# A change to a kernel

A Trainium2 kernel in raw Bass. Each change is traced through the code before it is run; then its result is given, and at the end why.

## The inputs

The reference program's inputs, by name, type and shape:

~~~text
L0_attn_hidden_states: float32 [8, 256, 256]
L0_attn_in_proj_w: float32 [4640, 256]
L0_attn_z_bias: float32 [256]
L0_attn_conv_w: float32 [4352, 4]
L0_attn_conv_b: float32 [4352]
L0_attn_D: float32 [32]
L0_attn_out_proj_w: float32 [256, 256]
L0_attn_norm1_w: float32 [256]
L0_attn_norm2_w: float32 [256]
L0_attn_gate_w: float32 [1024, 256]
L0_attn_up_w: float32 [1024, 256]
L0_attn_down_w: float32 [256, 1024]
L0_ffn_W: float32 [256, 256]
L0_ffn_gate_w: float32 [8, 256]
L0_ffn_A: float32 [8, 16, 256]
L0_ffn_B: float32 [8, 256, 16]
L1_attn_Wq: float32 [256, 256]
L1_attn_bq: float32 [256]
L1_attn_Wk: float32 [256, 256]
L1_attn_bk: float32 [256]
L1_attn_Wv: float32 [256, 256]
L1_attn_bv: float32 [256]
L1_attn_Wo: float32 [256, 256]
L1_attn_bo: float32 [256]
L1_ffn_router_w: float32 [64, 256]
L1_ffn_router_bias: float32 [64]
L1_ffn_gate_w: float32 [64, 64, 256]
L1_ffn_up_w: float32 [64, 64, 256]
L1_ffn_down_w: float32 [64, 256, 64]
L1_ffn_sh_gate_w: float32 [2, 256, 256]
L1_ffn_sh_up_w: float32 [2, 256, 256]
L1_ffn_sh_down_w: float32 [2, 256, 256]
~~~

## The kernel

This version passes the check below. Parts that the changes do not touch are left out, as marked.

~~~python
from contextlib import ExitStack
import concourse.bass as bass
from concourse import mybir
ALU = mybir.AluOpType
ACT = mybir.ActivationFunctionType
AX = mybir.AxisListType
F32 = mybir.dt.float32
BF16 = mybir.dt.bfloat16
U32 = mybir.dt.uint32
P = 128
D = 256
DC = D // P
SEQ = 256
TOKENS = 8 * SEQ
GROUP = 512
ROUNDS = TOKENS // GROUP
TILES = GROUP // P
SEQS = GROUP // SEQ
EPS = 1e-5
HEADS = 32
STATE = 64
HEADDIM = D // HEADS
TAPS = 4
PAIRS = HEADS // 2
# ... lines 25 to 30 stand in the diff
LW = D + EXPERTS0 + EXPERTS0 * RANK
AHEADS = 16
DK = D // AHEADS
APAIRS = SEQS * AHEADS // 2
# ... lines 35 to 41 left out
class BankPlan:
    def __init__(self, banks, full, drained):
        self.banks, self.full_sems, self.drained_sems = banks, full, drained
        self.place, self.count, self.bank_of = {}, [0] * len(banks), {}
        self.base = [0] * len(banks)
# ... lines 47 to 56 left out
    def before(self, key, r):
        b, n = self.place[key, r]
        return self.drained_sems[b], self.base[b] + n + 1
    def full(self, key, r):
        b, n = self.place[key, r]
        return self.full_sems[b], self.base[b] + n + 1
    def drained(self, key, r):
        b, n = self.place[key, r]
        return self.drained_sems[b], self.base[b] + n + 2
# ... lines 66 to 71 left out
        self.sem, self.per = sem, per
    def at(self, r, n):
        return r * self.per + n
def sandwich(nc, A, out):
    with ExitStack() as ctx:
        def sb(name, shape, dt=F32):
            return ctx.enter_context(nc.sbuf_tensor(name, shape, dt))
# ... lines 79 to 84 left out
        def signal(name, per):
            return Signal(sem(name), per)
# ... lines 87 to 93 left out
        cum_dram = nc.dram_tensor("cum_dram", (HEADS, SEQS, TRI), F32, kind="Internal").ap()
        x3_dram = nc.dram_tensor("x3_dram", (TOKENS, D), F32, kind="Internal").ap()
        sh_dram = nc.dram_tensor("sh_dram", (TOKENS, D), F32, kind="Internal").ap()
        ident = sb("ident", [P, P])
# ... lines 98 to 103 stand in the diff
        iota = sb("iota", [P, P])
        half = sb("half", [P, TILES])
        parity = sb("parity", [P, 8])
# ... lines 107 to 146 left out
        xc = sb("xc", [P, DC, GROUP])
# ... lines 148 to 151 left out
        dec = sb("dec", [P, 6, TRI])
        turned_p = sb("turned_p", [P, 4, TRI])
        prT = [turned_p[:, 2 * i:2 * i + 2, :] for i in range(2)] + [dec[:, 2 * i:2 * i + 2, :] for i in range(3)] \
            + [hf[:, 6:8, :].rearrange("p f n -> p (f n)")[:, 0:2 * TRI].rearrange("p (i l) -> p i l", i=2)]
        sc = [turned_p[:, 2 * i:2 * i + 2, :] for i in range(2)] \
            + [x.rearrange("p t d -> p (t d)")[:, 0:2 * TRI].rearrange("p (e l) -> p e l", e=2)
               for x in (u[:, :, :], h1[:, :, :])]
        sp_a = hf[0:HEADS, 6, :]
        sp_b = hf[0:HEADS, 7, :]
        cumP = hf[0:HEADS, 5, :]
        crow = [x.rearrange("p a b -> p (a b)")[:, 0:2 * TRI].rearrange("p (e l) -> p e l", e=2)
                for x in (hf[:, 6:8, :], dec[:, 4:6, :], tmp[:, :, :], x1[:, :, :])]
        CROWS = len(crow)
        cum_tok = sb("cum_tok", [P, TILES, HEADS])
        sg = xc
        last_product = yg[:, 1, :].rearrange("p (b l) -> p b l", b=SEQS)[:, :, TAPS - 1:SEQ]
# ... lines 168 to 208 left out
        before = sb("before", [P, TILES + 1, E1], BF16)
# ... lines 210 to 213 left out
        steps = [(p, b) for p in range(PAIRS - 2) for b in range(SEQS)] \
            + [(p, b) for b in range(SEQS) for p in (PAIRS - 2, PAIRS - 1)]
        step_of = {pb: g for g, pb in enumerate(steps)}
        uses = [(p, b, e) for p, b in steps for e in range(2)]
        LAST = ROUNDS - 1
        SHARED = [(0, 0), (1, 0), (0, 1), (1, 1)]
        def ffn_steps(r):
            if r == 0:
                return [("G", "U", f) for f in range(FF // P)]
            keys = []
# ... lines 224 to 227 left out
            return keys
        plan = BankPlan(banks, full, drained)
        for j in range(2):
            plan.use(("T", "mix", j), 6 + j, -1)
        for r in range(ROUNDS):
# ... lines 233 to 237 left out
            plan.use("cumT", 7, r)
# ... lines 239 to 246 left out
            for c in range(DC):
                plan.use(("XT", c), 2 + c, r)
# ... lines 249 to 251 left out
            for g, (p, b) in enumerate(steps):
# ... lines 253 to 317 left out
        ALL = slice(0, TILES)
        H = [slice(0, 2), slice(2, 4)]
        POWERS = [H[0], H[1]] + 3 * [H[0], H[0], H[1], H[1]]
        consts_in = sem("consts_in")
# ... lines 322 to 339 left out
        exp_dt = signal("exp_dt", 1)
        cum_ready = signal("cum_ready", 1)
        cum_out = sem("cum_out")
        crow_in = [sem(f"crow_in{i}") for i in range(CROWS)]
        tap3 = signal("tap3", PAIRS - 3)
        conv_sum = signal("conv_sum", PAIRS - 3)
        decayed = signal("decayed", 64)
        masked = signal("masked", 64)
        y_added = signal("y_added", 64)
        yg_ready = signal("yg_ready", 1 + SEQS)
        sumsq = signal("sumsq", TILES)
        hw_ready = signal("hw_ready", 2)
        lora_top = signal("lora_top", 2)
        lora_exp = signal("lora_exp", 2)
        lora_added = signal("lora_added", TILES)
# ... lines 355 to 392 left out
        shx = [piece.rearrange("p (a d) -> p a d", a=2)
               for home in (dec[:, :, :], turned_p[:, :, :], xc[:, :, :], sz[:, :, :], yg[:, :, :], w_sgu[:, :, :])
# ... lines 395 to 398 left out
        tail.base = plan.count
# ... lines 400 to 406 left out
        sums.base = [n + m for n, m in zip(tail.base, tail.count)]
# ... lines 408 to 424 left out
        def load_experts(sp, p):
            for g in (2 * p, 2 * p + 1):
                sp.dma_start(egu[g], A["w_egu"][:, :, g * EG:(g + 1) * EG, :]).then_inc(e_in[p], 16)
                rows = slice(g % 2 * F1, g % 2 * F1 + F1)
# ... lines 429 to 446 left out
        def tail_tensor(pe):
            def turn(p):
# ... lines 449 to 451 left out
                for i in range(2):
                    for k in range(DC):
                        o = (i * DC + k) * P
                        mm = pe.transpose(tail[("XG", p)][:, o:o + P], xg[2 * p + i][:, k * P:(k + 1) * P],
                                          ident[:, :])
                mm.then_inc(tail.fills(("XG", p)), 1)
            def gate_up(p):
# ... lines 459 to 461 left out
                for i in range(2):
                    for e in range(EG):
                        rows = slice(CAP * e, CAP * (e + 1))
# ... lines 465 to 468 left out
            def turn_hidden(p):
                pe.wait_ge(*tail.drained(("GU", p), 0))
                pe.wait_ge(*tail.before(("HT", p), 0))
                pe.transpose(tail[("HT", p)][:, 0:P], eh[p % 2], ident[:, :]).then_inc(tail.fills(("HT", p)), 1)
# ... lines 473 to 504 left out
        def tail_scalar(act):
# ... lines 506 to 524 left out
            def diagonals(i):
                if i >= 2:
                    act.wait_ge(*sums.full(("SUM", i - 2), 0))
                for k in range(TOPK):
                    w = wts[:, i // TILES, i % TILES * TOPK + k:i % TILES * TOPK + k + 1]
                    ins = act.activation(diag[i % 2][:, k, :], ident[:, :], ACT.Copy, scale=w)
# ... lines 531 to 570 left out
        def tail_vector(dve, shared_gate, routed_chosen_logits, routed_top, routed_weights):
            def result_rows():
                steps = [0]
                def step(ins):
                    steps[0] += 1
                    ins.then_inc(table_chain, 1)
                    dve.wait_ge(table_chain, steps[0])
                step(dve.scalar_tensor_tensor(row_f[:, :], table[:, 0, :], 64.0, table[:, 1, :], ALU.mult, ALU.add))
# ... lines 579 to 581 left out
                dve.scalar_tensor_tensor(yidx[:, :], row_f[:, :], -float(TOPK), empty[:, :], ALU.add, ALU.add)\
# ... lines 583 to 611 left out
            def finish(i):
# ... lines 613 to 617 left out
                dve.tensor_tensor(ot[i % 4], shx[i][:, 1, :], a, ALU.add).then_inc(out_ready.sem, 1)
            for i in range(TOKENS // P):
# ... lines 620 to 622 left out
                dve.tensor_tensor(acc[s], sums[("SUM", i)][:, 0:D], shx[i][:, 0, :], ALU.add)\
# ... lines 624 to 628 left out
                dve.tensor_scalar(ve[:, s:s + 1], mv[:, s, 1:2], EPS, None, ALU.add).then_inc(var2.sem, 1)
# ... lines 630 to 635 left out
        def tok(r, n=GROUP, o=0):
            return slice(r * GROUP + o, r * GROUP + o + n)
        @block.sync
        def _(sp):
            for b in drained:
                sp.sem_inc(b, 1)
# ... lines 642 to 648 stand in the diff
                              (chan[:, :, :], "chan"), (conv_w[:, :, :], "conv_w"), (conv_b[:, :], "conv_b")):
                sp.dma_start(dst, A[name]).then_inc(consts_in, 16)
            edges = [0] + [2 * D + HEADS + 2 * P * n for n in (*PROJ_PAIRS, PAIRS)]
# ... lines 652 to 655 left out
            def load_weights(g):
# ... lines 657 to 668 left out
                if g == 11:
                    sp.dma_start(att_rows[:, :, :], A["att_rows"].broadcast_to([P, 2, D])).then_inc(w_sem["att"], 16)
                    sp.dma_start(w_rt[:, :, :], A["w_rt"]).then_inc(w_sem["moe"], 16)
                    sp.dma_start(rt_bias[:, :], A["rt_bias"].broadcast_to([P, E1])).then_inc(w_sem["moe"], 16)
# ... lines 673 to 678 left out
            def broadcast_rows(r):
                sp.wait_ge(cum_ready.sem, cum_ready.at(r, 1))
                settle(sp)
                by_seq = cumP[:, :].rearrange("h (b l) -> h b l", b=SEQS)
                sp.dma_start(cum_dram[:, :, 0:SEQ], by_seq).then_inc(cum_out, 16)
                sp.dma_start(cum_dram[:, :, SEQ:TRI], by_seq[:, :, P:SEQ]).then_inc(cum_out, 16)
# ... lines 685 to 689 left out
                for g in range(2 * PAIRS):
                    p, b = steps[g]
# ... lines 692 to 699 left out
                    sp.dma_start(crow[g % CROWS], cum_dram[h:h + 5:4, b, :].unsqueeze(0)
                                 .broadcast_to([P, 2, TRI])).then_inc(crow_in[g % CROWS], 16)
# ... lines 702 to 759 left out
        def transposes(pe, stage, n, src, j, r):
# ... lines 761 to 766 left out
            for c in range(DC):
                for i in range(2):
                    mm = pe.transpose(plan.of(key, r)[:, c * HALF + i * P:c * HALF + (i + 1) * P],
                                      src[:, 2 * j + i, c * P:(c + 1) * P], ident[:, :])
# ... lines 771 to 777 left out
        def first_linears(pe, stage, parts, r, turned_round):
            for j in range(2):
                pe.wait_ge(*plan.drained(("T", stage, j), turned_round))
                tokens = slice(j * HALF, (j + 1) * HALF)
# ... lines 782 to 790 left out
        def on_diagonal(bank):
            return bank[:, :].rearrange("p (b n) -> p b n", n=P)[:, 0:3:2, :]
        def x_block(t, q, hq):
            return x_pad[:, t, q * P + 32 * hq:q * P + 32 * (hq + 1)]
        def of_pair(k):
            b, c, e = k // 8, k // 4 % 2, k // 2 % 2
            return b, c, e, [(8 * c + 2 * g + e, slice(32 * g, 32 * g + 32)) for g in (2 * (k % 2), 2 * (k % 2) + 1)]
        def pair_banks(key):
            return both_cb[plan.bank_of[key] // 2 - 1]
        def diagonals_apart(x):
# ... lines 801 to 807 stand in the diff
            for n in range(16):
                pe.matmul(plan.of(("T", "mix", 0), -1)[:, :], zeros_bf[:, 0:P], zeros_bf[:, :], start=True, stop=True)
# ... lines 810 to 815 stand in the diff
                pe.wait_ge(*plan.before(key, d))
                for i in range(2):
                    t = 2 * j + i
                    for k in range(DC):
# ... lines 820 to 864 left out
            x_cols = [slice(D + c * P, D + (c + 1) * P) for c in range(DC)]
            dt_cols = slice(2 * D, 2 * D + HEADS)
# ... lines 867 to 869 left out
            for r in range(ROUNDS):
                def project_bc(p, w):
                    o = 2 * D + HEADS + (2 * p + w) * P
                    linear(pe, ("BC", p, w), w_in, slice(o, o + P), r)
                pe.wait_ge(w_proj[1], 16)
                for w in range(2):
                    project_bc(0, w)
                pe.wait_ge(cum_ready.sem, cum_ready.at(r, 1))
# ... lines 878 to 885 stand in the diff
                if r > 0:
                    transposes(pe, "moe", 4, xf, 1, r - 1)
                for w in range(2):
                    project_bc(1, w)
                for c in range(DC):
# ... lines 891 to 898 stand in the diff
                    p, b, e = uses[n]
                    rows = slice(e * STATE, (e + 1) * STATE)
# ... lines 901 to 909 stand in the diff
                    for i in range(2):
                        for n in ns:
                            p, b, e = uses[n]
# ... lines 913 to 915 left out
                            o = b * SEQ
                            if i == 0:
                                pe.matmul(y[:, o:o + SEQ], x_block(2 * b, q, hq), s[:, 0:SEQ],
                                          start=False, stop=False, skip_group_check=True)
                            else:
                                pe.matmul(y[:, o + P:o + SEQ], x_block(2 * b + 1, q, hq),
                                          s[:, SEQ:TRI], start=False, stop=True,
                                          skip_group_check=True).then_inc(y_added.sem, 1)
# ... lines 924 to 931 stand in the diff
                        if p < PAIRS - 1:
                            pe.wait_ge(*plan.drained(("BC", p, w), r))
                            if w == 1 and p >= 2:
# ... lines 935 to 945 left out
                    else:
                        b = p - (PAIRS - 2)
                        for i in range(2):
# ... lines 949 to 953 left out
                            if b == 1 and i == 0:
                                add_y(*steps[g - 1])
# ... lines 956 to 974 left out
                add_y(*steps[-1])
# ... lines 976 to 985 left out
                first_linears(pe, "ffn", [(("G", 0), w_gu, slice(0, P)), (("U", 0), w_gu, slice(FF, FF + P))],
                              r, r)
                for gk, uk, f in ffn_steps(r)[1:]:
# ... lines 989 to 992 left out
                    else:
                        linear(pe, ("G", f), w_gu, slice(f * P, (f + 1) * P), r)
                        linear(pe, ("U", f), w_gu, slice(FF + f * P, FF + (f + 1) * P), r)
# ... lines 996 to 1020 left out
                for j in range(2):
                    pe.wait_ge(hw_ready.sem, hw_ready.at(r, j + 1))
                    pe.wait_ge(*plan.before(("LT", j), r))
                    for i in range(2):
                        mm = pe.transpose(plan[("LT", j)][:, i * P:(i + 1) * P], hw[:, 2 * j + i, :], ident[:, :])
# ... lines 1026 to 1035 left out
                def queries_or_keys(name, c, j):
                    key, cols = (name, c, j), slice(j * HALF, (j + 1) * HALF)
# ... lines 1038 to 1055 left out
                def scores(n, k):
# ... lines 1057 to 1066 left out
                    if k is not None:
                        bt, ct, et, heads_t = of_pair(k)
                        ot = bt * SEQ
# ... lines 1070 to 1072 left out
                    for half_of_keys in range(2):
                        if n is not None:
                            for i, (h, rows) in enumerate(heads):
                                qh, kh = qT[e][rows, c, o:o + SEQ], kT[e][rows, c, o:o + SEQ]
# ... lines 1077 to 1079 left out
                                else:
                                    mm = pe.matmul(S[:, i, P:TRI], qh[:, P:SEQ], kh[:, 0:SEQ], start=False,
# ... lines 1082 to 1084 left out
                        if k is not None:
                            for i, (h, rows) in enumerate(heads_t):
                                qh, kh = qT[et][rows, ct, ot:ot + SEQ], kT[et][rows, ct, ot:ot + SEQ]
                                if half_of_keys == 0:
                                    pe.matmul(diagonals_apart(ST[:, i, :]), kh[:, 0:P], qh[:, 0:SEQ], start=True,
                                              stop=False, skip_group_check=True)
                                else:
                                    mm = pe.matmul(ST[:, i, P:SEQ], kh[:, P:SEQ], qh[:, P:SEQ], start=False,
# ... lines 1093 to 1095 left out
                def turn_maxima(q):
                    pe.wait_ge(*plan.drained(("S", 4 * q + 3), r))
                    pe.wait_ge(*plan.before(("NM", q), r))
                    for i in range(2):
                        mm = pe.transpose(plan[("NM", q)][:, i * P:(i + 1) * P], nmax[:, q % 2, i, :], ident[:, :])
                    mm.then_inc(plan.fills(("NM", q)), 1)
                def add_o(four, parts=(0, 1)):
# ... lines 1103 to 1106 left out
                    for i in parts:
                        for k in (2 * four, 2 * four + 1):
                            b, c, e, heads = of_pair(k)
                            for x, (h, rows) in enumerate(heads):
                                o = plan[key][rows, 0:SEQ]
# ... lines 1112 to 1116 left out
                                else:
                                    mm = pe.matmul(o[:, P:SEQ], v, probs[:, P:SEQ], start=False, stop=True,
# ... lines 1119 to 1173 left out
            shared_down(0, LAST)
            add_to_table(LAST)
            shared_down(1, LAST)
# ... lines 1177 to 1183 stand in the diff
                cols = slice(j * HALF, (j + 1) * HALF)
                if scale is None:
                    ins = act.activation((uT_moe if stage == "moe" else uT)[:, :, cols], plan.of(key, r)[:, :]
# ... lines 1187 to 1192 left out
            def softplus(r):
                act.wait_ge(*plan.full("dt", r))
                act.activation(sp_a[:, :], plan["dt"][0:HEADS, :], ACT.Abs).then_inc(dt_abs.sem, 1)
# ... lines 1196 to 1222 left out
            for r in range(ROUNDS):
                def first_tap(key, dst, j):
                    act.wait_ge(*plan.full(key, r))
                    act.activation(dst, plan[key][:, :], ACT.Identity, bias=conv_b[:, j:j + 1],
                                   scale=conv_w[:, j, TAPS - 1:TAPS]).then_inc(tap0.sem, 1)
                def tap_product(p):
# ... lines 1229 to 1231 left out
                    x = plan[key][:, :].rearrange("p (b l) -> p b l", b=SEQS)[:, :, 0:SEQ - TAPS + 1]
                    act.activation(last_product, x, ACT.Copy, scale=conv_w[:, 18 + p, 0:1]).then_inc(tap3.sem, 1)
                for c in range(DC):
                    first_tap(("X", c), xc[:, c, :], c)
                for w in range(2):
                    first_tap(("BC", 0, w), bc[:, 0, w, :], 2 + 16 * w)
                act.wait_ge(*plan.full("cumT", r))
                act.activation(cum_tok[:, :, :], plan["cumT"][:, 0:TILES * HEADS]
                               .rearrange("p (t h) -> p t h", t=TILES), ACT.Copy)\
                                   .then_inc(plan.drains("cumT"), 1)
# ... lines 1242 to 1251 left out
                for c in range(DC):
                    act.wait_ge(*plan.full(("XT", c), r))
                    src = plan[("XT", c)][:, :].rearrange("p (t q h d) -> p t q h d", t=TILES, q=4, h=4)
                    for q in range(4):
                        o = (4 * c + q) * P
                        dst = x_pad[:, :, o:o + 160].rearrange("p t (h s) -> p t h s", h=4)[:, :, :, 0:8]
                        ins = act.activation(dst, src[:, :, q, :, :], ACT.Copy)
                    ins.then_inc(plan.drains(("XT", c)), 1)
                act.wait_ge(*plan.drained("cumT", r))
                def decay(g):
                    p, b = steps[g]
                    for e in range(2):
                        n = 2 * g + e
                        h = head_of(p, e)
                        act.wait_ge(masked.sem, masked.at(r, n + 1))
                        if g >= 2 and e == 0:
                            act.wait_ge(*plan.drained(("CB", *steps[g - 2]), r))
                        act.activation(dec[:, n % 4, 0:SEQ], crow[g % CROWS][:, e, 0:SEQ], ACT.Exp,
                                       bias=cum_tok[:, 2 * b, h:h + 1], scale=-1.0)
                        act.activation(dec[:, n % 4, SEQ:TRI], crow[g % CROWS][:, e, SEQ:TRI], ACT.Exp,
                                       bias=cum_tok[:, 2 * b + 1, h:h + 1], scale=-1.0).then_inc(decayed.sem, 1)
                decay(0)
                for g in range(2 * PAIRS):
                    p, b = steps[g]
# ... lines 1276 to 1314 left out
                def keep_queries_or_keys(name, c, j):
                    key, cols = (name, c, j), slice(j * HALF, (j + 1) * HALF)
                    act.wait_ge(*plan.full(key, r))
                    for e in range(2):
                        if name == "Q":
                            ins = act.activation(qT[e][:, c, cols], plan.of(key, r)[:, cols], ACT.Identity,
                                                 bias=qbias[:, c, e:e + 1], scale=parity[:, 6 + e:7 + e])
                        else:
                            ins = act.activation(kT[e][:, c, cols], plan.of(key, r)[:, cols], ACT.Identity,
                                                 bias=kbias[:, c, e:e + 1], scale=parity[:, 4 + e:5 + e])
# ... lines 1325 to 1333 left out
                for k in range(APAIRS):
# ... lines 1335 to 1337 left out
                    act.activation(prT[k % 6], pair_banks(("ST", k))[:, :, 0:TRI], ACT.Exp)\
# ... lines 1339 to 1362 left out
        def _(pool):
# ... lines 1364 to 1381 left out
            def spread_rows(d):
                pool.wait_ge(groups_ready.sem, groups_ready.at(d, 1))
                settle(pool)
                for h in range(2):
                    pool.tensor_tensor(oh_rows[:, :, h, :], in_group[:, :, :], row_parts[:, h, :].unsqueeze(2)
                                       .broadcast_to([P, TILES * TOPK, EGROUPS]), ALU.mult)\
                                           .then_inc(rows_ready.sem, 1)
                pool.wait_ge(rows_ready.sem, rows_ready.at(d, 2))
                settle(pool)
                pool.tensor_scalar(row_parts[:, 0, :], row_parts[:, 0, :], float(GROUP * TOPK // 64), None, ALU.add)\
# ... lines 1392 to 1406 stand in the diff
                        pool.wait_ge(*plan.drained(("BC", p, 1), r))
                        settle(pool)
                        x = bc[:, p % 3, 1, :].rearrange("p (b l) -> p b l", b=SEQS)[:, :, TAPS - 1:SEQ]
                        pool.tensor_tensor(x, x, last_product, ALU.add).then_inc(conv_sum.sem, 1)
                def keep_causal(ks):
                    for k in ks:
                        pool.wait_ge(*plan.drained(("ST", k), r))
                        settle(pool)
                        for i in range(2):
                            x = prT[k % 6][:, i, 0:SEQ].rearrange("p (b n) -> p b n", n=P)
                            pool.affine_select(x, x, pattern=[[0, 2], [1, P]], base=0, channel_multiplier=-1,
                                               compare_op=ALU.is_ge, fill=0.0).then_inc(causal.sem, 1)
# ... lines 1419 to 1434 left out
        def _(dve):
# ... lines 1436 to 1443 left out
            def ahead_moments(r):
# ... lines 1445 to 1448 left out
                dve.tensor_scalar(ve1[:, :], mv1[:, :, 1], EPS, None, ALU.add).then_inc(ahead_var.sem, 1)
            def ahead_second_variance(r):
# ... lines 1451 to 1454 left out
                dve.tensor_scalar(ve1[:, :], sm1[:, :], EPS, None, ALU.add).then_inc(ahead_var.sem, 1)
# ... lines 1456 to 1468 left out
            ahead_moments(0)
            ahead_second_variance(0)
            for j in range(2):
# ... lines 1472 to 1478 stand in the diff
            dve.memset(ones_bf[:, :], 1.0)
            dve.memset(ones[:, :], 1.0)
            for c in range(DC):
                for e in range(2):
                    dve.scalar_tensor_tensor(kbias[:, c, e:e + 1], chan[:, c, 5:6], parity[:, 4 + e:5 + e],
                                             parity[:, 2 + e:3 + e], ALU.mult, ALU.add)
                    dve.tensor_tensor(qbias[:, c, e:e + 1], chan[:, c, 4:5], parity[:, 6 + e:7 + e], ALU.mult)
# ... lines 1486 to 1493 left out
            def tap(r, s, chunks, taps_done):
                for n, (key, dst, j) in enumerate(chunks):
# ... lines 1496 to 1500 left out
                for n, (key, dst, j) in enumerate(chunks):
                    d = dst.rearrange("p (b l) -> p b l", b=SEQS)[:, :, s:SEQ]
                    x = plan[key][:, :].rearrange("p (b l) -> p b l", b=SEQS)[:, :, 0:SEQ - s]
                    ins = dve.scalar_tensor_tensor(d, x, conv_w[:, j, TAPS - 1 - s:TAPS - s], d,
                                                   ALU.mult, ALU.add)
# ... lines 1506 to 1511 left out
            def tap_and_drain(r, s, key, dst, j):
                dve.wait_ge(chain, last_tap[0])
                d = dst.rearrange("p (b l) -> p b l", b=SEQS)[:, :, s:SEQ]
                x = plan[key][:, :].rearrange("p (b l) -> p b l", b=SEQS)[:, :, 0:SEQ - s]
                dve.scalar_tensor_tensor(d, x, conv_w[:, j, TAPS - 1 - s:TAPS - s], d, ALU.mult, ALU.add)\
                    .then_inc(plan.drains(key), 1)
            last_tap = [0]
            def sum_dt(r):
                dve.wait_ge(*plan.full("dt", r))
                dt = plan["dt"][0:HEADS, :]
                dve.wait_ge(dt_log.sem, dt_log.at(r, 1))
                dve.scalar_tensor_tensor(sp_b[:, :], dt, 0.0, sp_a[:, :], ALU.max, ALU.add)\
                    .then_inc(plan.drains("dt"), 1)
                dve.wait_ge(*plan.drained("dt", r))
                for b in range(SEQS):
                    ins = dve.tensor_tensor_scan(cumP[:, b * SEQ:(b + 1) * SEQ], ones[0:HEADS, :].broadcast_to([HEADS, SEQ]),
                                                 sp_b[:, b * SEQ:(b + 1) * SEQ], 0.0, ALU.mult, ALU.add)
                ins.then_inc(cum_ready.sem, 1)
                dve.wait_ge(cum_ready.sem, cum_ready.at(r, 1))
            def tap_x(r, s):
                tap(r, s, [(("X", c), xc[:, c, :], c) for c in range(DC)], [0])
# ... lines 1533 to 1540 left out
            def routed_logits(d):
# ... lines 1542 to 1548 left out
                link(dve.tensor_tensor(biased[:, :, :], lgt[:, :, :],
                                       rt_bias[:, :].unsqueeze(1).broadcast_to([P, TILES, E1]), ALU.add))
            def routed_experts(d):
# ... lines 1552 to 1560 left out
                link(dve.tensor_tensor(oh, ixf[:, :, :].unsqueeze(3).broadcast_to([P, TILES, TOPK, E1]),
                                       iota[:, 0:E1].unsqueeze(1).unsqueeze(1).broadcast_to([P, TILES, TOPK, E1]),
                                       ALU.is_equal))
            def routed_counts(d):
                with nc.allow_low_precision(reason="sums of zeros and ones up to one are exact"):
                    link(dve.tensor_reduce(chosen[:, :, :], oh.rearrange("p t k e -> p t e k"), AX.X, ALU.add))
                for t in range(TILES):
                    ins = dve.tensor_tensor(before[:, t + 1, :], before[:, t, :], chosen[:, t, :], ALU.add)
# ... lines 1569 to 1571 left out
            def routed_chosen_logits(d):
                link(dve.tensor_tensor(prod, oh, lgt[:, :, :].unsqueeze(2).broadcast_to([P, TILES, TOPK, E1]),
                                       ALU.mult))
                link(dve.tensor_reduce(lk[:, :, :], prod, AX.X, ALU.add))
            def routed_groups(d):
                link(dve.tensor_scalar(group_u[:, :, :], ix[:, :, 0:TOPK], 2, None, ALU.logical_shift_right))
                link(dve.tensor_copy(group_f[:, :, :], group_u[:, :, :]))
                dve.tensor_tensor(in_group[:, :, :], group_f[:, :, :].rearrange("p t k -> p (t k)").unsqueeze(2)
                                  .broadcast_to([P, TILES * TOPK, EGROUPS]),
                                  iota[:, 0:EGROUPS].unsqueeze(1).broadcast_to([P, TILES * TOPK, EGROUPS]),
                                  ALU.is_equal).then_inc(groups_ready.sem, 1)
            def routed_slots(d):
                dve.wait_ge(*plan.full("pos", d))
                dve.tensor_tensor(
                    prod, oh, plan["pos"][:, 0:TILES * E1].rearrange("p (t e) -> p t e", t=TILES)
                    .unsqueeze(2).broadcast_to([P, TILES, TOPK, E1]), ALU.mult).then_inc(plan.drains("pos"), 1)
                dve.wait_ge(*plan.drained("pos", d))
                link(dve.tensor_copy(before[:, 0, :], before[:, TILES, :]))
                link(dve.tensor_reduce(slot[:, :, :], prod, AX.X, ALU.add))
                link(dve.tensor_scalar(over[:, :, :], slot[:, :, :], float(CAP), float(4 * SLOTS),
                                       ALU.is_ge, ALU.mult))
# ... lines 1593 to 1607 left out
            def add_rows(d):
                dve.wait_ge(*plan.full("table", d))
                dve.tensor_tensor(table[:, :, :], table[:, :, :],
                                  plan["table"][:, 0:2 * EGROUPS].rearrange("p (h g) -> p h g", h=2),
                                  ALU.add).then_inc(plan.drains("table"), 1)
# ... lines 1613 to 1622 left out
            for r in range(ROUNDS):
                norms = [0]
                def ask(variance, cols):
                    norms[0] += 1
                    dve.tensor_scalar(ve[:, cols], variance, EPS, None, ALU.add).then_inc(var_ready.sem, 1)
# ... lines 1628 to 1813 left out
                def low_rank_sum(j):
                    answered()
                    for t in (2 * j, 2 * j + 1):
                        dve.scalar_tensor_tensor(x1[:, t, :], plan[("L", t)][:, 0:D], rs[:, t:t + 1], x1[:, t, :],
                                                 ALU.mult, ALU.add).then_inc(plan.drains(("L", t)), 1)
# ... lines 1819 to 1839 left out
                def keep_values(j):
                    dve.wait_ge(*plan.full(("V", j), r))
                    for i in range(2):
                        src = plan[("V", j)][:, i * D:(i + 1) * D].rearrange("p (h d) -> p h d", d=DK)
# ... lines 1844 to 1846 left out
                def attended(j):
                    dve.wait_ge(*plan.full(("W", j), r))
                    dve.tensor_tensor(h1[:, H[j], :],
                                      plan[("W", j)][:, :].rearrange("p (t d) -> p t d", t=2),
                                      att_rows[:, 1, :].unsqueeze(1).broadcast_to([P, 2, D]),
                                      ALU.add).then_inc(plan.drains(("W", j)), 1)
# ... lines 1853 to 1869 left out
                def maxima(n):
# ... lines 1871 to 1874 left out
                    for i, cols in enumerate((slice(0, P), slice(P, TRI))):
# ... lines 1876 to 1878 left out
                def keep_maxima(q):
                    b, c = divmod(q, DC)
                    dve.wait_ge(*plan.full(("NM", q), r))
                    for e in range(2):
                        x = qT[e][:, c, b * SEQ:(b + 1) * SEQ]
                        ins = dve.scalar_tensor_tensor(x, plan[("NM", q)][:, 0:SEQ], parity[:, 2 + e:3 + e], x,
                                                       ALU.mult, ALU.add)
                    ins.then_inc(plan.drains(("NM", q)), 1)
                def outputs(f):
# ... lines 1888 to 1894 left out
                    dve.transpose(flat, plan[key][:, 0:SEQ]).then_inc(plan.drains(key), 1)
                    dve.wait_ge(*plan.drained(key, r))
                    link(dve.reciprocal(inverse[e], turned_o[e][:, :, DK]))
                    link(dve.tensor_tensor(scaled_o[:, :, e, :], turned_o[e][:, :, 0:DK],
                                           inverse[e].unsqueeze(2).broadcast_to([P, 8, DK]), ALU.mult))
                    if e == 1:
                        dve.transpose(oT[:, c, b * SEQ:(b + 1) * SEQ], tmp[:, 2, :]).then_inc(o_ready.sem, 1)
# ... lines 1902 to 1951 left out
def _layouts(np, i):
    f = np.float32
    def chunks(w):
        return np.ascontiguousarray(w.reshape(-1, 128, w.shape[1]).transpose(1, 0, 2))
    def channels(*vs):
        out = np.zeros((128, 2, 8), f)
# ... lines 1958 to 1960 left out
    k, q = np.arange(128)[:, None], np.arange(128)[None, :]
    low = np.where(q >= k, 0.0, -1e30).astype(f)
    att = [i["L1_attn_" + n] for n in ("Wq", "Wk", "Wv", "Wo")]
    heads = [4 * (4 * (p // 8) + 2 * (p % 2) + e) + p % 8 // 2 for p in range(16) for e in range(2)]
    state = (np.array(heads)[:, None] * 64 + np.arange(64)).ravel()
    conv_rows = np.concatenate([np.arange(256), 256 + state, 2304 + state])
    pairs = 512 + state.reshape(16, 1, 128) + 2048 * np.arange(2)[None, :, None]
    proj_rows = np.concatenate([np.arange(512), np.arange(4608, 4640), pairs.ravel()])
    rows = (4 * (128 * np.arange(4)[None, :, None] + np.arange(128)[:, None, None])
            + np.arange(4)[None, None, :] + 4).reshape(128, 16)
    gu = np.concatenate([i["L1_ffn_gate_w"], i["L1_ffn_up_w"]], 1)
    a = {
        "x": np.ascontiguousarray(i["L0_attn_hidden_states"].reshape(-1, 256)),
        "ident": np.eye(128, dtype=f),
        "iota": np.tile(np.arange(128, dtype=f), (128, 1)),
        "parity": np.stack([side * w for w, side in
                            [(1.0, s) for s in (np.arange(128) % 32 < 16, np.arange(128) % 32 >= 16)]
                            + [(1.0, np.arange(128) % 32 == n) for n in (16, 0)]
                            + [(1.0, np.arange(128) % 32 != n) for n in (16, 0)]
                            + [(0.25, s) for s in (np.arange(128) % 32 < 16, np.arange(128) % 32 >= 16)]], 1).astype(f),
# ... lines 1981 to 1986 stand in the diff
        "conv_b": np.ascontiguousarray(i["L0_attn_conv_b"][conv_rows].reshape(34, 128).T),
        "w_in": chunks(i["L0_attn_in_proj_w"][proj_rows].T),
        "w_out": chunks(i["L0_attn_out_proj_w"].T),
        "w_gu": chunks(np.concatenate([i["L0_attn_gate_w"], i["L0_attn_up_w"]], 0).T),
        "w_dn": chunks(i["L0_attn_down_w"].T),
        "w_lora": chunks(np.concatenate([i["L0_ffn_W"], i["L0_ffn_gate_w"],
                                         i["L0_ffn_A"].reshape(128, 256)], 0).T),
        "w_lb": np.ascontiguousarray(i["L0_ffn_B"].transpose(0, 2, 1).reshape(128, 256)),
        "w_att": np.ascontiguousarray(np.stack(att, 1).reshape(2, 128, 4, 256).transpose(1, 0, 2, 3)),
        "att_rows": np.stack([i["L1_attn_bv"], i["L1_attn_bo"]])[None],
        "w_rt": chunks(i["L1_ffn_router_w"].T),
        "rt_bias": i["L1_ffn_router_bias"][None, :],
        "w_sgu": chunks(np.concatenate([i["L1_ffn_sh_gate_w"].reshape(512, 256),
                                        i["L1_ffn_sh_up_w"].reshape(512, 256)], 0).T),
        "w_sdn": chunks(i["L1_ffn_sh_down_w"].transpose(0, 2, 1).reshape(512, 256)),
        "w_egu": np.ascontiguousarray(gu.transpose(2, 0, 1).reshape(2, 128, 64, 128).transpose(1, 0, 2, 3)),
        "w_edn": np.ascontiguousarray(i["L1_ffn_down_w"].transpose(2, 0, 1)),
    }
    return {n: np.ascontiguousarray(v) for n, v in a.items()}
# ... lines 2006 to 2018 left out
~~~

## The check

Each version is built for the chip and then run in the instruction-level simulator with its race detector on. The run must end, and the outputs must be finite and agree with the reference within bounds. A version can fail by a data race, a semaphore race, a deadlock, NaN or inf, wrong values, a read of memory that it has not written, or a refusal by the build. The simulator fills memory that was never written with NaN and refuses most reads of bytes that still belong to an earlier tile.

## Change 1, to the kernel above

~~~diff
--- before.py
+++ after.py
@@ -25,6 +25,7 @@
 PROJ = 2 * D + 2 * HEADS * STATE + HEADS
 QUADS = HEADS // 4
 HALF = GROUP // 2
+KEYS = P // 2
 TRI = 3 * P
 FF = 1024
 EXPERTS0, RANK, LORA_ALPHA = 8, 16, 16.0
@@ -98,6 +99,7 @@
         ident_bf = sb("ident_bf", [P, P], BF16)
         qkey_mask = sb("qkey_mask", [P, 2 * P], BF16)
         earlier = sb("earlier", [P, P], BF16)
+        late_keys = sb("late_keys", [P, P])
         ones_bf = sb("ones_bf", [P, P], BF16)
         zeros_bf = sb("zeros_bf", [P, 512], BF16)
         ones = sb("ones", [P, 1])
@@ -642,7 +644,7 @@
             for free in (x3_out, sh_out, xn_out, *stored):
                 sp.sem_inc(free, CREDIT)
             sp.dma_start(xin[:, :, :], A["x"][0:GROUP, :].rearrange("(t p) d -> p t d", p=P)).then_inc(x_in, 16)
-            for dst, name in ((ident[:, :], "ident"), (iota[:, :], "iota"), (parity[:, :], "parity"),
+            for dst, name in ((ident[:, :], "ident"), (iota[:, :], "iota"), (parity[:, :], "parity"), (late_keys[:, :], "late_keys"),
                               (cstage[:, 1, 0:2 * P], "qkey_mask"),
                               (cstage[:, 0, TRI:512], "earlier"),
                               (row_parts[:, :, :], "row_parts"),
@@ -801,7 +803,7 @@
             return x.rearrange("p (b n) -> p b n", n=P)[:, 0:3:2, :]
         @block.tensor
         def _(pe):
-            pe.wait_ge(consts_in, 144)
+            pe.wait_ge(consts_in, 160)
             pe.wait_ge(*plan.before(("T", "mix", 0), -1))
             pe.wait_ge(zeros_ready, 1)
             pe.wait_ge(ahead_var.sem, ahead_var.at(0, 1))
@@ -810,6 +812,11 @@
             for j in range(2):
                 transposes(pe, "mix", 0, u, j, -1)
             pe.wait_ge(w_proj[0], 16)
+            def turn_keys(b, dst, src, one):
+                if b == 0:
+                    return pe.transpose(dst, src, one)
+                pe.matmul(dst[KEYS:P, :], src[:, 0:KEYS], one, start=True, stop=True)
+                return pe.matmul(dst[0:KEYS, :], src[:, KEYS:P], one, start=True, stop=True)
             def route(j, d):
                 key = ("R", j)
                 pe.wait_ge(*plan.drained(("T", "moe", j), d))
@@ -878,8 +885,8 @@
                 pe.wait_ge(*plan.before("cumT", r))
                 settle(pe)
                 for t in range(TILES):
-                    mm = pe.transpose(plan["cumT"][:, t * HEADS:(t + 1) * HEADS],
-                                      cumP[:, t * P:(t + 1) * P], ident[0:HEADS, 0:HEADS])
+                    mm = turn_keys(t // 2, plan["cumT"][:, t * HEADS:(t + 1) * HEADS],
+                                   cumP[:, t * P:(t + 1) * P], ident[0:HEADS, 0:HEADS])
                 mm.then_inc(plan.fills("cumT"), 1)
                 for c in range(DC):
                     linear(pe, ("Z", c), w_in, slice(c * P, (c + 1) * P), r)
@@ -891,8 +898,8 @@
                     pe.wait_ge(*plan.drained(("X", c), r))
                     pe.wait_ge(*plan.before(("XT", c), r))
                     for t in range(TILES):
-                        mm = pe.transpose(plan[("XT", c)][:, t * P:(t + 1) * P],
-                                          xc[:, c, t * P:(t + 1) * P], ident[:, :])
+                        mm = turn_keys(t // 2, plan[("XT", c)][:, t * P:(t + 1) * P],
+                                       xc[:, c, t * P:(t + 1) * P], ident[:, :])
                     mm.then_inc(plan.fills(("XT", c)), 1)
                 pe.wait_ge(*plan.drained(("XT", 1), r))
                 def products(n):
@@ -901,9 +908,12 @@
                     B, C = bc[rows, p % 3, 0, :], bc[rows, p % 3, 1, :]
                     o = b * SEQ
                     cb = both_cb[n // 2 % 2]
-                    pe.matmul(cb[:, e, 0:SEQ], B[:, o:o + P], C[:, o:o + SEQ], start=True, stop=True)
-                    return lambda: pe.matmul(cb[:, e, SEQ:TRI], B[:, o + P:o + SEQ],
-                                             C[:, o + P:o + SEQ], start=True, stop=True)
+                    def half_chunk(j):
+                        keys = slice((j + b) % 2 * KEYS, ((j + b) % 2 + 1) * KEYS)
+                        first = KEYS * (j % 2) + SEQ * (j // 2)
+                        return pe.matmul(cb[keys, e, first:(SEQ, TRI)[j // 2]], B[:, o + j * KEYS:o + (j + 1) * KEYS],
+                                         C[:, o + j * KEYS:o + SEQ], start=True, stop=True)
+                    return half_chunk
                 def add_y(p, b):
                     pe.wait_ge(*plan.drained(("CB", p, b), r))
                     ns = [2 * step_of[i, b] + e for i in (p - 1, p) for e in range(2)]
@@ -924,8 +934,10 @@
                 def states_times_queries(g):
                     p, b = steps[g]
                     pe.wait_ge(*plan.before(("CB", p, b), r))
-                    for second in [products(n) for n in (2 * g, 2 * g + 1)]:
-                        mm = second()
+                    both = [products(n) for n in (2 * g, 2 * g + 1)]
+                    for j in (0, 1, 3, 2):
+                        for half_chunk in both:
+                            mm = half_chunk(j)
                     mm.then_inc(plan.fills(("CB", p, b)), 1)
                 for p in range(PAIRS):
                     for w in range(2):
@@ -1177,7 +1189,7 @@
             tail_tensor(pe)
         @block.scalar
         def _(act):
-            act.wait_ge(consts_in, 144)
+            act.wait_ge(consts_in, 160)
             def turned(stage, j, r, scale=None):
                 key = ("T", stage, j)
                 act.wait_ge(*plan.full(key, r))
@@ -1392,15 +1404,20 @@
                     .then_inc(row_chain.sem, 1)
                 pool.wait_ge(row_chain.sem, row_chain.at(d, 1))
                 settle(pool)
+            pool.wait_ge(consts_in, 160)
             for r in range(ROUNDS):
                 for g in range(2 * PAIRS):
                     pool.wait_ge(crow_in[g % CROWS], (r * (2 * PAIRS // CROWS) + g // CROWS) * 16 + 16)
                     settle(pool)
                     for e in range(2):
                         diagonal = crow[g % CROWS][:, e, :].rearrange("p (b l) -> p b l", l=P)[:, 0:3:2, :]
-                        pool.affine_select(diagonal, diagonal, pattern=[[0, 2], [1, P]], base=0,
-                                           channel_multiplier=-1, compare_op=ALU.is_ge,
-                                           fill=1e30).then_inc(masked.sem, 1)
+                        if steps[g][1] == 0:
+                            pool.affine_select(diagonal, diagonal, pattern=[[0, 2], [1, P]], base=0,
+                                               channel_multiplier=-1, compare_op=ALU.is_ge,
+                                               fill=1e30).then_inc(masked.sem, 1)
+                            continue
+                        pool.tensor_tensor(diagonal, diagonal, late_keys[:, :].unsqueeze(1).broadcast_to([P, 2, P]),
+                                           ALU.add).then_inc(masked.sem, 1)
                     p = g // 2
                     if g % 2 == 1 and 2 <= p < PAIRS - 1:
                         pool.wait_ge(tap3.sem, tap3.at(r, p - 1))
@@ -1472,7 +1489,7 @@
                 ahead_layernorm(0, j, xin)
             for j in range(2):
                 ahead_rmsnorm(0, j)
-            dve.wait_ge(consts_in, 144)
+            dve.wait_ge(consts_in, 160)
             dve.tensor_copy(ident_bf[:, :], ident[:, :])
             dve.tensor_copy(qkey_mask[:, :], cstage[:, 1, 0:2 * P])
             dve.tensor_copy(earlier[:, :], cstage[:, 0, TRI:512])
@@ -1981,6 +1998,7 @@
         "qkey_mask": np.concatenate([low.T, low.T], 1),
         "row_parts": np.stack([rows // 64, rows % 64], 1).astype(f),
         "earlier": (k < q).astype(f),
+        "late_keys": np.where(q >= (k + 64) % 128, 0.0, 1e30).astype(f),
         "chan": channels(i["L0_attn_z_bias"], np.repeat(i["L0_attn_D"], 8), i["L0_attn_norm1_w"],
                          i["L0_attn_norm2_w"], i["L1_attn_bq"], i["L1_attn_bk"]),
         "conv_w": np.ascontiguousarray(i["L0_attn_conv_w"][conv_rows].reshape(34, 128, 4).transpose(1, 0, 2)),
~~~

### Trace

1. The hunks, in order.
- `KEYS = 64`.
- New SBUF tensor `late_keys`, [128, 128] fp32, 512 bytes per partition.
- One more DMA in the constants loop, incrementing `consts_in`.
- The Tensor, Scalar and Vector waits go from 144 to 160, and Pool gains a wait for 160.
- `turn_keys` replaces the transposes into `plan["cumT"]` (bank 7) and `("XT", c)` (banks 2 and 3).
- `products` writes the `CB` banks by four matmuls of 64 keys instead of two of 128, issued j = 0, 1, 3, 2.
- Pool masks `crow` for b = 1 by adding `late_keys` in place of `affine_select`.
- The host adds array `late_keys`.

2. `consts_in`. The old list is ident, iota, parity, qkey_mask, earlier, row_parts, chan, conv_w, conv_b: 9 × 16 = 144. With `late_keys` there are 10 DMAs and the total is 160. All three old waits printed become 160. An intermediate count proves nothing by the Trainium skill's DMA page, but 160 is the full total, so all ten have landed. Pool waits for 160 before the round loop, hence before its first read of `late_keys`. The increments reach 160, so no wait hangs. Closed.

3. `turn_keys` shapes. For t = 0, 1, `t // 2` is 0 and the old transpose runs. For t = 2, `dst[64:128, :]` gets `src[:, 0:64].T @ one`, and `dst[0:64, :]` gets `src[:, 64:128].T @ one`. For XT: stationary [128, 64], moving [128, 128], output [64, 128]. For cumT: stationary [32, 64], moving [32, 32], output [64, 32], columns 64:96. The contraction dimensions agree and the output partitions start at 0 or 64, which the Trainium skill's TensorE page allows for a column tile. All operands are fp32, into fp32 PSUM.
 Does `start=True` harm the neighbours? By the PSUM page it clears bits over bank × quadrants and leaves data. Nothing accumulates in these banks at this point, so tiles t = 0, 1 keep their values. Partition k of tiles 2 and 3 now holds token (k + 64) % 128. The increment sits on the last matmul, and matmuls complete in program order. Closed.

4. Can an identity matmul bring in NaN through 0 × value? The contraction covers 128 channels of `xc`, or 32 rows of `cumP`. `xc` is written for every channel and token by `first_tap`; `cumP` is written over both sequences by the scans and waited for by `cum_ready`. Finite values give finite sums with one nonzero term each. Closed.

5. `products`, step g = 0 (p = 0, b = 0, o = 0).
 j = 0: keys 0:64, columns 0:256, C 0:256, 256 wide.
 j = 1: partitions 64:128, columns 64:256, C 64:256, 192 wide.
 j = 2: partitions 0:64, columns 256:384, C 128:256, 128 wide.
 j = 3: partitions 64:128, columns 320:384, C 192:256, 64 wide.
 Every width matches. Step g = 1 (b = 1, o = 256): j = 0 lands on partitions 64:128 and j = 1 on 0:64, B starts at 256 and 320, the C ranges end at 512. This is the rotation of step 3. At g = 31, step (15, 1), o is again 256 and the same ranges hold; `p % 3` is 0 in `bc`. The closure binds its own B, C, cb, e, b, o per call of `products`, so collecting `both` first is sound.

6. Parts no longer written: for b = 0, partitions 64:128 of columns 0:64 and 256:320; for b = 1, partitions 0:64 of the same columns. Are they masked? At b = 0 partition k ≥ 64 with query q < 64 has q - k < 0, so fill 1e30. At b = 1 partition k < 64 stands for key k + 64, and `q >= (k + 64) % 128` fails for q < 64, so 1e30. Both diagonal blocks, 0 and 2 of `[:, 0:3:2, :]`, get it. `ACT.Exp` with `scale=-1.0` then gives exactly 0 in `dec`.
 A zero decay cancels only a finite stale value, so what do these PSUM bytes hold on first use? `both_cb[n // 2 % 2]` alternates, and `pair_banks` uses `bank_of // 2 - 1`, so the pairs are banks 2-3 and 4-5.
 Banks 2 and 3: XT writes columns 0:512 on all partitions, tiles 2 and 3 in both halves, every round, before `states_times_queries`. Finite.
 Banks 4 and 5: the placements of X, Z, dt and BC lie in omitted plan lines. X, Z and BC are full-width 512-token linears of 128 channels by their readers (`plan[key][:, :]`, for X and BC also viewed as p b l); dt covers only 32 partitions. Before g = 1 of round 0 there are two X, two Z and four BC products, in addition to dt. Whether one of the full ones covers each of banks 4 and 5 cannot be read off. This is the open risk.

7. Later contents of those banks: earlier CB products of the same pair, attention scores, other products. Even scores masked with -1e30 are finite, and times 0 they vanish. At g = 28 to 31 the order is (14,0), (15,0), (14,1), (15,1), so bank pair 4-5 gets b = 0 at g = 29 and pair 2-3 gets b = 1 at g = 30. The skipped half changes, but its stale bytes are scores from g = 27 or g = 28, finite. Closed.

8. Tile conflicts. For e = 0 the contraction rows are 0:64, for e = 1 they are 64:128: different row tiles. The PSUM page forbids different row tiles into one bank × quadrant at once. `cb[:, e, ...]` separates e by the pair of banks, so each bank is written by one row tile only. Within a bank, halves 0:64 and 64:128 are different column tiles, which that page permits. The order 0, 1, 3, 2 repeats a column tile between 1 and 3, harmless. The last matmul is j = 2, e = 1; it carries the `CB` increment, and completion is in program order, so all eight are covered.

9. Readers of rotated data. `decay` takes `cum_tok[:, 2 * b, h]` and `[:, 2 * b + 1, h]`: rotated for b = 1, as are the CB partitions. `add_y` contracts `x_block(2 * b)` and `x_block(2 * b + 1)` with `s` over partitions; both sides are rotated together, and the sum over keys does not depend on order. The off-diagonal block 1 (keys 0:128, queries 128:256) is written whole: j = 0 and j = 1 both reach column 256. It needs no mask. `crow` is a broadcast over partitions, so rotation does not touch it.

10. Pool masking. `diagonal` is [128, 2, 128] fp32 in SBUF, and `late_keys` broadcast has the same shape. No PSUM operand. A value plus 1e30 is 1e30 in fp32, and plus 0.0 is unchanged. Each core works in its own partitions. Each path increments `masked` once per e: 64 per round, matching `signal("masked", 64)`. `continue` skips only the rest of the current pass of the e loop, so the conv sum code still runs. The `crow_in` wait comes first.

11. The host array: k is [128, 1], q [1, 128], result [128, 128] fp32, matching the tile. How A declares its names is left out. SBUF growth is 512 bytes; the total cannot be formed.

12. Weighing. Indices, rotation, mask and counts agree throughout. The riskiest access is the Vector read of the skipped 64 × 64 corners, closed for banks 2-3 by the XT write and for the mask by `q >= (k + 64) % 128`. Banks 4-5 in round 0 rest on an omitted placement, though the number of full-width products before them makes coverage likely. If it fails, it does so first as a read of unwritten PSUM. The forecast is a pass.

Verdict before the run: it passes the check (chance of passing: 73 in 100).

### Result

The version passed the check. It also gave the right result on a Trainium2 chip.

## Why change 1 passed

A near version failed with a data race:

~~~text
RaceCondition: Serialization hazard (Pool instruction with Q7 core 4 reading SBUF partitions 64-79 then Pool instruction with Q7 core 0 reading SBUF partitions 64-79): the earlier instruction is Pool instruction #16 and engine Pool is only synchronized with Pool instructions through #14 when the current instruction issues; two Q7 cores both reading, or both writing, the same 16 SBUF partitions at the same time can corrupt data and hang the Pool engine (seen on trn2 hardware). Make the Pool engine wait for the earlier instruction's completion before it issues the current one.
Earlier instruction:
[cut]
~~~

From that version to this one (the hunks that bear on the fault; 8 others are left out):

~~~diff
--- before.py
+++ after.py
@@ -1406,4 +1405,5 @@
                 pool.wait_ge(row_chain.sem, row_chain.at(d, 1))
                 settle(pool)
+            pool.wait_ge(consts_in, 160)
             for r in range(ROUNDS):
                 for g in range(2 * PAIRS):
@@ -1417,11 +1417,6 @@
                                                fill=1e30).then_inc(masked.sem, 1)
                             continue
-                        late, early = diagonal[0:KEYS, :, :], diagonal[KEYS:P, :, 0:KEYS]
-                        pool.affine_select(late, late, pattern=[[0, 2], [1, P]], base=-KEYS,
-                                           channel_multiplier=-1, compare_op=ALU.is_ge,
-                                           fill=1e30).then_inc(masked.sem, 1)
-                        pool.affine_select(early, early, pattern=[[0, 2], [1, KEYS]], base=0,
-                                           channel_multiplier=-1, compare_op=ALU.is_ge,
-                                           fill=1e30).then_inc(masked.sem, 1)
+                        pool.tensor_tensor(diagonal, diagonal, late_keys[:, :].unsqueeze(1).broadcast_to([P, 2, P]),
+                                           ALU.add).then_inc(masked.sem, 1)
                     p = g // 2
                     if g % 2 == 1 and 2 <= p < PAIRS - 1:
@@ -2004,4 +1999,5 @@
         "row_parts": np.stack([rows // 64, rows % 64], 1).astype(f),
         "earlier": (k < q).astype(f),
+        "late_keys": np.where(q >= (k + 64) % 128, 0.0, 1e30).astype(f),
         "chan": channels(i["L0_attn_z_bias"], np.repeat(i["L0_attn_D"], 8), i["L0_attn_norm1_w"],
                          i["L0_attn_norm2_w"], i["L1_attn_bq"], i["L1_attn_bk"]),
~~~

The place where this could most easily have broken is the Pool mask for the rotated keys of b = 1. The rule comes from the message: two Q7 cores must not both read, or both write, the same 16 SBUF partitions at once. The cores are counted from the start partition of the operand. The Trainium skill's GPSIMD page adds that consecutive Pool instructions are no barrier between cores.

The near version masked in two pieces, and `early` was `diagonal[KEYS:P, :, 0:KEYS]`, which starts at partition 64, so core 0 read 64-79. An instruction starting at 0 over 128 partitions reads them with core 4. The likely pair is a full-width `affine_select` of a b = 0 step, then `early`; `late` covers only 0-63 and cannot be the core 4 side. That the two touch different `crow` buffers does not help, because the hazard goes by partitions.

The passing line `pool.tensor_tensor(diagonal, diagonal, late_keys[:, :].unsqueeze(1).broadcast_to([P, 2, P]),` starts at 0 and spans all 128 partitions, as the b = 0 select does. Core k therefore meets the same partitions in both. The table `np.where(q >= (k + 64) % 128, 0.0, 1e30)` carries the rotation instead, and `pool.wait_ge(consts_in, 160)` orders its first read after its load.

The trace in hindsight. The forecast was right. Step 10 decided the Pool part, but only in "Each core works in its own partitions"; it never asked whether every operand starts at partition 0, which is what the near version's run turns on. Step 6 with step 5 closed the unwritten corners by mask and by the XT writes for banks 2 and 3. For banks 4 and 5 it rested on the left-out plan lines and called coverage likely; the simulator pass settles that no unwritten read is reported there. Step 12's "Vector read" of the corners also rests on left-out lines. The recounts hold: 160 for ten loads, 64 masks per round, widths 256, 192, 128 and 64, eight matmuls per step.

To carry over. When a Pool mask is cut into partition ranges, count the Q7 cores from each operand's start partition and compare with the Pool instructions not yet waited for; a full-width operand from partition 0 with the pattern in a table keeps each core on the same partitions.
